# A change to a kernel

A Trainium2 kernel in raw Bass. Each change is traced through the code before it is run; then its result is given, and at the end why.

## The inputs

The reference program's inputs, by name, type and shape:

~~~text
x: float32 [8, 256, 256]
ctx_1024: float32 [8, 256, 256]
mask_SxS_bc0: bool [256, 256]
mask_BxSxS2_if1: int32 [8, 256, 256]
L0_xattn_Wq: float32 [256, 256]
L0_xattn_bq: float32 [256]
L0_xattn_Wk: float32 [256, 256]
L0_xattn_bk: float32 [256]
L0_xattn_Wv: float32 [256, 256]
L0_xattn_bv: float32 [256]
L0_xattn_gamma: float32 [256]
L0_xattn_beta: float32 [256]
L0_ffn_gate_w: float32 [8, 256]
L0_ffn_experts_gate_up: float32 [8, 704, 256]
L0_ffn_experts_down: float32 [8, 256, 352]
L0_ffn_shared_gate_w: float32 [704, 256]
L0_ffn_shared_up_w: float32 [704, 256]
L0_ffn_shared_down_w: float32 [256, 704]
L0_ffn_shared_expert_gate_w: float32 [1, 256]
L1_xattn_Wq: float32 [256, 256]
L1_xattn_Wk: float32 [256, 256]
L1_xattn_Wv: float32 [256, 256]
L1_xattn_hist_W: float32 [256, 512]
L1_xattn_hist_b: float32 [512]
L1_xattn_hist_ln_g: float32 [512]
L1_xattn_hist_ln_b: float32 [512]
L1_xattn_ctx_W1: float32 [512, 128]
L1_xattn_ctx_b1: float32 [128]
L1_xattn_ctx_W2: float32 [128, 1]
L1_xattn_ctx_b2: float32 [1]
L1_xattn_kg_W1: float32 [512, 256]
L1_xattn_kg_b1: float32 [256]
L1_xattn_kg_ln_g: float32 [256]
L1_xattn_kg_ln_b: float32 [256]
L1_xattn_kg_W2: float32 [256, 144]
L1_xattn_kg_b2: float32 [144]
L1_xattn_proj_W: float32 [256, 256]
L1_xattn_proj_b: float32 [256]
L1_ffn_Wg: float32 [256, 8]
L1_ffn_bg: float32 [8]
L1_ffn_W1: float32 [8, 256, 1024]
L1_ffn_b1: float32 [8, 1024]
L1_ffn_W2: float32 [8, 1024, 256]
L1_ffn_b2: float32 [8, 256]
L2_xattn_Wq: float32 [256, 256]
L2_xattn_bq: float32 [256]
L2_xattn_Wk: float32 [256, 256]
L2_xattn_bk: float32 [256]
L2_xattn_Wv: float32 [256, 256]
L2_xattn_bv: float32 [256]
L2_ffn_router_w0: float32 [256, 32]
L2_ffn_wg0: float32 [32, 256, 128]
L2_ffn_wu0: float32 [32, 256, 128]
L2_ffn_wd0: float32 [32, 128, 256]
L2_ffn_router_w1: float32 [256, 32]
L2_ffn_wg1: float32 [32, 256, 128]
L2_ffn_wu1: float32 [32, 256, 128]
L2_ffn_wd1: float32 [32, 128, 256]
L3_xattn_Wq: float32 [256, 256]
L3_xattn_bq: float32 [256]
L3_xattn_Wk: float32 [256, 256]
L3_xattn_bk: float32 [256]
L3_xattn_Wv: float32 [256, 256]
L3_xattn_bv: float32 [256]
L3_xattn_Wo: float32 [256, 256]
L3_xattn_bo: float32 [256]
L3_ffn_w_router: float32 [256, 32]
L3_ffn_w_gate: float32 [32, 256, 256]
L3_ffn_w_up: float32 [32, 256, 256]
L3_ffn_w_down: float32 [32, 256, 256]
~~~

## The kernel

This version passes the check below. Parts that the changes do not touch are left out, as marked.

~~~python
from contextlib import ExitStack
import concourse.bass as bass
from concourse import mybir
F32 = mybir.dt.float32
BF16 = mybir.dt.bfloat16
I32 = mybir.dt.int32
U32 = mybir.dt.uint32
U8 = mybir.dt.uint8
ALU = mybir.AluOpType
ACT = mybir.ActivationFunctionType
X = mybir.AxisListType.X
P = 128
B, SEQ, D = 8, 256, 256
TILES = B * SEQ // P
DC = D // P
QC = SEQ // P
HEADS, HD = 16, 16
GH = 4
# ... lines 19 to 24 left out
class Steps:
    def __init__(self, engine, semaphore):
        self.engine, self.semaphore, self.n = engine, semaphore, 0
    def done(self, instruction):
        instruction.then_inc(self.semaphore, 1)
        self.n = self.n + 1
        self.engine.wait_ge(self.semaphore, self.n)
class Core:
    def __init__(self, nc, whole):
        self.nc, self.whole = nc, whole
    def keep(self, name, shape, dtype=F32):
        return self.whole.enter_context(self.nc.sbuf_tensor(name, shape, dtype))
class Stage:
    def __init__(self, core, name):
        self.core, self.name, self.nc = core, name, core.nc
        self.stack = ExitStack()
# ... lines 41 to 48 left out
    def sb(self, name, shape, dtype=F32):
        return self.stack.enter_context(self.nc.sbuf_tensor(f"{self.name}_{name}", shape, dtype))
    def psum(self, name, shape, dtype=F32):
        return self.stack.enter_context(self.nc.psum_tensor(f"{self.name}_{name}", shape, dtype))
    def sem(self, name):
        self.sems.append(self.nc.alloc_semaphore(f"{self.name}_{name}"))
        return self.sems[-1]
# ... lines 56 to 59 left out
class RowNorm:
# ... lines 61 to 82 left out
    def scales(self, v, g):
# ... lines 84 to 86 left out
        v.scalar_tensor_tensor(self.shift[:, self.tiles(g)], self.mv[:, self.tiles(g), 0], -1.0,
                               self.rstd[:, self.tiles(g)], ALU.mult, ALU.mult).then_inc(self.scaled, 1)
    def row(self, act, t):
        act.wait_ge(self.scaled, t // self.group + 1)
        act.activation(self.xn[:, t, :], self.src[:, t, :], ACT.Identity, bias=self.shift[:, t:t + 1],
                       scale=self.rstd[:, t:t + 1]).then_inc(self.rows_ready, 1)
# ... lines 93 to 113 left out
def first_attention_stage(core, name, x, x_rows, xn, xnT, ctxT, w_dram, gain_bias, router_dram, logits, ident, ones, eps):
    W3 = 3 * DC * D
    GROUPS, GT = B // 2, 4
    with Stage(core, name) as s:
# ... lines 118 to 129 left out
        warm = s.sb("warm", [P, 2])
# ... lines 131 to 153 left out
        def bank_free(engine, norm, k):
            n = [m is norm and l == k for m, l in turns].index(True)
            if n:
                before, l = turns[n - 1]
                engine.wait_ge(before.columns_ready, l + 1)
# ... lines 159 to 267 left out
        def _(act):
# ... lines 269 to 296 left out
            for b in range(B + 2):
                if b < B:
# ... lines 299 to 301 left out
                    for qc in range(QC):
                        last = act.activation(probs[:, qc, :], ps_s[:, qc, :], ACT.Exp,
                                              bias=negmax[:, b % 2, qc:qc + 1], accum_out=total[:, b % 2, qc:qc + 1])
# ... lines 305 to 328 left out
        def _(v):
# ... lines 330 to 334 left out
            def place_value(b):
                v.wait_ge(v_projected, b + 1)
                if b >= 2:
                    v.wait_ge(mixed, b - 1)
                v.tensor_tensor(vv[:, b % 2, :, :], ps_v[:, :, :], bv[:, :].unsqueeze(1).to_broadcast([P, QC, D]),
                                ALU.add).then_inc(v_ready, 1)
# ... lines 341 to 351 left out
            def apply_post(g):
# ... lines 353 to 359 left out
                for t in range(GT * g, GT * (g + 1)):
                    v.scalar_tensor_tensor(x[:, t, :], row[:, t % GT, :], post.rstd[:, t:t + 1], x[:, t, :],
                                           ALU.mult, ALU.add).then_inc(summed, 1)
# ... lines 363 to 403 left out
class FirstRows:
# ... lines 405 to 413 left out
    def wait(self, engine, j):
        u = j % self.ahead
        engine.wait_ge(self.x_in[u], 16 * (self.past[u] + j // self.ahead + 1))
# ... lines 417 to 420 left out
def route_stage(core, name, lg, E, K, NT, tb, ones, xn, xn_dram, first, bias=None, capacity=None, factor=1.0,
                prefetch=None, late=None):
    NK, CH = TILES * K, 4
    with Stage(core, name) as s:
# ... lines 425 to 453 left out
            bias_sb = s.sb("bias", [P, E])
        block = s.block()
        @block.sync
        def _(sp):
            if bias is not None:
                sp.dma_start(bias_sb[:, :], bias.to_broadcast([P, E])).then_inc(bias_loaded, 16)
# ... lines 460 to 477 left out
        def _(act):
# ... lines 479 to 481 left out
            for c in range(NK // CH):
# ... lines 483 to 486 left out
                for n in range(0, CH, K):
                    last = act.activation(digits[:, c % 2, n:n + K, 1, :], tile_hot[:, c % 2, n:n + K, :], ACT.Copy,
                                          scale=float((CH * c + n) // K))
                last.then_inc(chunk_ready, 1)
        @block.tensor
        def _(pe):
            out = ps_tok[:, 0:2 * NT]
            pe.wait_ge(hot_ready, 1)
            flat = hot[:, :, :].rearrange("p t e -> p e t")
            pe.matmul(ps_all, tb.ones16[:, :], flat).then_inc(counted, 1)
            pe.matmul(ps_pos, tb.since[:, :], flat).then_inc(placed, 1)
# ... lines 498 to 505 left out
        def _(v):
# ... lines 507 to 518 left out
            v.tensor_tensor(ex[:, :, :], lg, over_e(top[:, :, 0]), ALU.subtract).then_inc(shifted, 1)
            v.tensor_tensor(ek[:, :, :], top[:, :, 0:K], top[:, :, 0:1].to_broadcast([P, TILES, K]),
                            ALU.subtract).then_inc(shifted, 1)
# ... lines 522 to 592 left out
            v.scalar_tensor_tensor(tb.token_of[:, 0:NT], ps_tok[:, NT:2 * NT], float(P), tokens[:, 0, :],
                                   ALU.mult, ALU.add).then_inc(token_ready, 1)
# ... lines 595 to 602 left out
def norm_route_stage(core, name, x, xn, xnT, router_dram, logits, ident, eps, prefetch):
    GT, PAIRS = 4, TILES // 2
    with Stage(core, name) as s:
        E = router_dram.shape[1] // DC
        router = s.sb("router", [P, DC, E])
        warm = s.sb("warm", [P, 1])
# ... lines 609 to 646 left out
def experts_stage(core, name, NT, rows, chunks, w_dram, tb, xn_dram, y_dram, ident, ones, biased=False, ahead=8,
# ... lines 648 to 652 left out
    with Stage(core, name) as s:
        w = s.sb("w", [P, ahead, W]) if early is None else early.w
        xg, xT = first.xg, s.sb("xT", [P, 2, DC, P])
        warm = s.sb("warm", [P, 1])
# ... lines 657 to 726 left out
        def _(act):
# ... lines 728 to 734 left out
            def nonlinear(j):
# ... lines 736 to 742 left out
                if biased:
                    for c in range(NF):
                        last = act.activation(h[:, p, c, :], ps_g[:, p, c * P:c * P + rows], ACT.Silu,
                                              bias=b1(u, c))
# ... lines 747 to 836 left out
def resident_experts_stage(core, name, NT, E, chunks, weights, slot, tb, first, xn_dram, y_dram, ident, ones,
# ... lines 838 to 843 left out
    with Stage(core, name) as s:
        xg, xT = first.xg, s.sb("xT", [P, 2, DC, P])
        warm = s.sb("warm", [P, 1])
# ... lines 847 to 944 left out
        def _(v):
# ... lines 946 to 956 left out
            def add_late(n):
# ... lines 958 to 962 left out
                v.scalar_tensor_tensor(late.x[:, t, :], late.rows[k][:, t, :], late.coef[:, n:n + 1], late.x[:, t, :],
                                       ALU.mult, ALU.add).then_inc(added, 1)
# ... lines 965 to 982 left out
def combine_norm_stage(core, name, K, tb, y_dram, x, xn, xnT, ident, eps, prefetch):
    GT, DEEP = 4, 8
    with Stage(core, name) as s:
        yg = s.sb("yg", [P, DEEP, K, D])
        warm = s.sb("warm", [P, 1])
# ... lines 988 to 1036 left out
def combine_store_stage(core, name, tb, y_dram, x, xn, out):
    GT = 4
    with Stage(core, name) as s:
# ... lines 1040 to 1050 left out
        def _(v):
            for g in range(TILES // GT):
# ... lines 1053 to 1055 left out
                for t in range(GT * g, GT * (g + 1)):
                    v.wait_ge(y_in[t], 16)
                    v.scalar_tensor_tensor(x[:, t, :], yg[:, t, :], tb.coef[:, t:t + 1], x[:, t, :],
                                           ALU.mult, ALU.add).then_inc(added, 1)
# ... lines 1060 to 1066 left out
def project_norm_stage(core, name, x, mixed, xn, xnT, w_dram, router_dram, logits, ident, eps):
    PAIRS, GT = TILES // 2, 4
    with Stage(core, name) as s:
        w, bias = s.sb("w", [P, DC * D]), s.sb("bias", [P, D])
# ... lines 1071 to 1073 left out
        warm = s.sb("warm", [P, 1])
# ... lines 1075 to 1082 left out
        def _(sp):
            sp.dma_start(bias[:, :], w_dram[0:1, DC * D:].to_broadcast([P, D])).then_inc(bias_loaded, 16)
# ... lines 1085 to 1087 left out
        def _(pool):
            pool.wait_ge(bias_loaded, 16)
            for k in range(PAIRS):
                pool.tensor_tensor(x[:, 2 * k:2 * k + 2, :], x[:, 2 * k:2 * k + 2, :],
                                   bias[:, :].unsqueeze(1).to_broadcast([P, 2, D]), ALU.add).then_inc(biased, 1)
# ... lines 1093 to 1161 left out
PLAIN, MASKED = range(2)
HALF = HEADS // 2
PIECES = 3
PRODUCTS = ((0, 0), (1, 0), (2, 0), (0, 1), (1, 1), (0, 2))
STACK = len(PRODUCTS) * HD
RUNS = tuple((HD * sum(range(n + 1, PIECES + 1)), n) for n in range(PIECES, 0, -1))
SLOTS = 4
LOOPS = 2 * B // SLOTS
VW = LANE
class HeadInputs:
    def __init__(self, s, w_dram, ctxT=None, mask=None, mask_type=I32):
        self.w_dram, self.ctxT, self.mask = w_dram, ctxT, mask
        WB = 3 * DC * D
        self.w, self.bv = s.sb("w", [P, WB + 2 * DC + D]), s.sb("bv", [P, D])
# ... lines 1176 to 1179 left out
    def load_mask(self, sp, b):
        sp.dma_start(self.mask_in[:, :, :].rearrange("p a n -> p (a n)"), self.mask[b * P:(b + 1) * P, :])\
            .then_inc(self.mask_loaded, 16)
# ... lines 1183 to 1185 left out
    def load_first(self, sp):
# ... lines 1187 to 1192 left out
        if self.mask is not None:
            self.load_mask(sp, 0)
def split_heads_stage(core, name, mode, xnT, inputs, dst, ident, ident16, ones):
    WB = 3 * DC * D
    ROUNDS = 2 * B
    masking = mode == MASKED
    stack_dmas = 2 * len(PRODUCTS)
    with Stage(core, name) as s:
        w, bv, ctx, ctx_loaded = inputs.w, inputs.bv, inputs.ctx, inputs.ctx_loaded
# ... lines 1202 to 1208 stand in the diff
        negmax, max_rest = s.sb("negmax", [P, HALF * QC]), s.sb("max_rest", [P, HALF * QC])
        max_pieces = s.sb("max_pieces", [P, P], BF16)
# ... lines 1211 to 1223 stand in the diff
        pieces_ready, scored, maxed, max_split, max_turned, rows_ready = (
            s.sem(n) for n in ("pieces_ready", "scored", "maxed", "max_split", "max_turned", "rows_ready"))
        stacked, max_placed = ([s.sem(f"{n}{r}") for r in range(SLOTS)] for n in ("stacked", "max_placed"))
        scoredT, exped, mixed, mixedT_ready, turned_back, taken, own = (
            s.sem(n) for n in ("scoredT", "exped", "mixed", "mixedT_ready", "turned_back", "taken", "own"))
        if masking:
            mask_in, mask_loaded = inputs.mask_in, inputs.mask_loaded
            mask_add = s.sb("mask_add", [P, 2, 2, QC * SEQ], BF16)
            masked = s.sb("masked", [P, 2, QC, SEQ])
            mask_ready, maskT_ready = s.sem("mask_ready"), s.sem("maskT_ready")
# ... lines 1234 to 1251 stand in the diff
        def fill_queries(engine, u):
            r = u % SLOTS
            engine.wait_ge(pieces_ready, u + 1)
# ... lines 1255 to 1268 stand in the diff
            def context(b):
# ... lines 1270 to 1283 stand in the diff
                if u + 3 < ROUNDS:
                    fill_queries(sp, u + 3)
                    fill_keys(sp, u + 3)
                if masking and u % 2 == 0 and u // 2 + 2 < B:
                    sp.wait_ge(maskT_ready, u // 2 + 2)
                    inputs.load_mask(sp, u // 2 + 2)
        @block.gpsimd
        def _(pool):
            pool.memset(vv[:, :, :, :, HD + 1:VW], 0.0)
            pool.memset(vv[:, :, :, :, HD:HD + 1], 1.0)
            pool.memset(max_pieces[:, PIECES * HALF * QC:], 0.0).then_inc(constants, 1)
            for u in range(SPLIT_BY_DVE, ROUNDS):
                split(pool, u)
        @block.tensor
        def _(pe):
            pe.wait_ge(w_loaded, 16)
            def project_query_key(u):
                b, p = divmod(u, 2)
                pe.wait_ge(ctx_loaded[b % 2], 16 * (b // 2 + 1))
                if u > 0:
                    pe.wait_ge(qk_taken, u)
                for c in range(DC):
                    pe.matmul(ps_qk[:, 0:SEQ], wq[:, c, p * P:(p + 1) * P], xnT[:, c, b * SEQ:(b + 1) * SEQ],
                              start=(c == 0), stop=(c == DC - 1))
                for c in range(DC):
                    last = pe.matmul(ps_qk[:, SEQ:2 * SEQ], wk[:, c, p * P:(p + 1) * P], ctx[:, b % 2, c, :],
                                     start=(c == 0), stop=(c == DC - 1))
                last.then_inc(projected, 1)
# ... lines 1312 to 1323 left out
            def score(u, h):
                n, r = HALF * u + h, u % SLOTS
                out = ps_m[:, h % 2, :]
                if h == 0:
                    pe.wait_ge(stacked[r], 16 * stack_dmas * (u // SLOTS + 1))
# ... lines 1329 to 1334 left out
            def turn_max(u):
                pe.wait_ge(max_split, u + 1)
                pe.wait_ge(v_placed, min(max(u + 2, 3), ROUNDS))
                pe.transpose(ps_r, max_pieces[:, :], ident16[:, :]).then_inc(max_turned, 1)
            def scoreT(u, h):
                n, r, b = HALF * u + h, u % SLOTS, u // 2
                out = ps_e[:, h % 2, :]
                if h == 0:
                    pe.wait_ge(rows_set, min(u // 2, 1) + 1)
                    pe.wait_ge(max_placed[r], 16 * (u // SLOTS + 1))
                    if masking:
                        pe.wait_ge(maskT_ready, b + 1)
# ... lines 1347 to 1386 left out
            for u in range(ROUNDS):
                if u + 4 < ROUNDS:
                    project_query_key(u + 4)
                for h in range(HALF):
                    scoreT(u, h)
                    if u + 2 < ROUNDS:
# ... lines 1393 to 1395 left out
                    if h == 2 and u + 1 < ROUNDS:
# ... lines 1397 to 1401 left out
                if u + 3 < ROUNDS:
                    project_value(u + 3, u + 2)
            mix(ROUNDS - 1, 1)
            turn_back(ROUNDS - 1)
        @block.scalar
        def _(act):
            act.activation(warm[:, :], ones[:, 0:1], ACT.Exp)
            def constant_rows(r0, r1):
                act.activation(stackK[STACK:STACK + PIECES, r0:r1, :, :].rearrange("a r j n -> a (r j n)"),
                               ones[STACK:STACK + PIECES, 0:1].to_broadcast([PIECES, (r1 - r0) * HALF * SEQ]),
                               ACT.Copy, scale=-1.0 if masking else 1.0).then_inc(rows_set, 1)
# ... lines 1413 to 1418 stand in the diff
                    act.wait_ge(turned_back, u)
                act.copy(mixedT[:, :], ps_o[:, :]).then_inc(mixedT_ready, 1)
            def place_max(u):
                r = u % SLOTS
                act.wait_ge(rows_ready, u + 1)
# ... lines 1424 to 1431 stand in the diff
            for u in range(ROUNDS):
                for h in range(HALF):
                    act.wait_ge(scoredT, HALF * u + h + 1)
# ... lines 1435 to 1440 stand in the diff
                        copy_max(u + 1)
                    if h == 3 and u + 1 < ROUNDS:
                        place_max(u + 1)
            copy_mixed(ROUNDS - 1)
        @block.vector
        def _(v):
# ... lines 1447 to 1461 stand in the diff
                if u == 0:
                    v.wait_ge(constants, 1)
                if u >= SLOTS:
                    v.wait_ge(mixed, 2 * (u - SLOTS) + 2)
                for tc in range(QC):
                    last = v.tensor_tensor(vv[:, r, tc, :, 0:HD],
                                           ps_v[:, tc * P:(tc + 1) * P].rearrange("p (j d) -> p j d", d=HD),
                                           bv[:, p * P:(p + 1) * P].rearrange("p (j d) -> p j d", d=HD), ALU.add)
                last.then_inc(v_placed, 1)
            def make_mask(which, b, ready):
                v.tensor_scalar(mask_add[:, which, b % 2, :], mask_in[:, which, :], 0.0, NEG_BIG,
                                ALU.is_equal, ALU.mult).then_inc(ready, 1)
            def masked_max(u, h):
# ... lines 1475 to 1480 left out
                for qc in range(QC):
                    m = QC * h + qc
                    last = v.tensor_tensor_reduce(out=masked[:, h % 2, qc, :],
                                                  in0=ps_m[:, h % 2, qc * SEQ:(qc + 1) * SEQ],
                                                  in1=mask_add[:, 0, b % 2, qc * SEQ:(qc + 1) * SEQ], scale=1.0,
# ... lines 1486 to 1488 left out
            def row_max(u, h):
                if masking:
                    return masked_max(u, h)
                v.wait_ge(scored, HALF * u + h + 1)
                v.tensor_reduce(negmax[:, QC * h:QC * (h + 1)],
                                ps_m[:, h % 2, :].rearrange("p (k n) -> p k n", k=QC), X,
                                ALU.max, negate=True).then_inc(maxed, 1)
            def split_max(u):
# ... lines 1497 to 1500 left out
                steps.done(v.tensor_tensor(max_rest[:, :], negmax[:, :], max_piece[0], ALU.subtract))
                steps.done(v.tensor_copy(max_piece[1], max_rest[:, :]))
                v.tensor_tensor(max_piece[2], max_rest[:, :], max_piece[1], ALU.subtract).then_inc(max_split, 1)
            def finish(u):
                b, p = divmod(u, 2)
                v.wait_ge(turned_back, u + 1)
                for n in range(2):
                    out = ps_b[:, n * SEQ:(n + 1) * SEQ].rearrange("p (q j d) -> p q j d", q=QC, j=GH)
                    last = v.reciprocal(inv[:, :, n * GH:(n + 1) * GH], out[:, :, :, HD])
                steps.done(last)
                for n in range(2):
                    out = ps_b[:, n * SEQ:(n + 1) * SEQ].rearrange("p (q j d) -> p q j d", q=QC, j=GH)
                    last = v.tensor_tensor(mixed_sb[:, :, n * GH:(n + 1) * GH, :], out[:, :, :, 0:HD],
                                           inv[:, :, n * GH:(n + 1) * GH].unsqueeze(3).to_broadcast([P, QC, GH, HD]),
                                           ALU.mult)
# ... lines 1516 to 1518 left out
                got = mixed_sb[:, :, :, :].rearrange("p q j d -> p q (j d)")
                if masking:
                    v.tensor_tensor(to, to, got, ALU.add)
                else:
                    v.tensor_copy(to, got)
            if masking:
# ... lines 1525 to 1551 stand in the diff
                    if masking and h == 2 and u % 2 == 0 and u // 2 + 1 < B:
                        make_mask(1, u // 2 + 1, maskT_ready)
                    if masking and h == 2 and u % 2 == 1 and (u + 3) // 2 < B:
                        v.wait_ge(mask_loaded, 16 * ((u + 3) // 2 + 1))
                        make_mask(0, (u + 3) // 2, mask_ready)
                    if h == 5 and u > 0:
                        finish(u - 1)
            finish(ROUNDS - 1)
def conv_heads_stage(core, name, xnT, inputs, dst, ident, ident16, ones, kernels):
    WB = 3 * DC * D
    ALL = SLOTS * HALF
    stack_dmas = 2 * len(PRODUCTS)
    def at(i, r):
        return i + r // SLOTS, r % SLOTS
    with Stage(core, name) as s:
        w, w_loaded, ctx, ctx_loaded = inputs.w, inputs.w_loaded, inputs.ctx, inputs.ctx_loaded
# ... lines 1568 to 1574 stand in the diff
        shifts, band = s.sb("shifts", [P, TAPS, P + 2]), s.sb("band", [P, 2, TAPS, P + 2])
        taps = s.sb("taps", [P, 2, HALF, TAPS * TAPS])
        sT = s.sb("sT", [P, 2, QC, SEQ + 2])
        mixes = s.sb("mixes", [P, 2, QC, SEQ])
        probs, probsT = s.sb("probs", [P, 2, QC, SEQ]), s.sb("probsT", [P, HALF, QC * SEQ])
        mixedT = s.sb("mixedT", [P, QC * SEQ])
        least = s.sb("least", [P, 2, QC])
        inv = s.sb("inv", [P, QC, HALF])
        mixed_sb = s.sb("mixed_sb", [P, QC, HALF, HD])
        warm = s.sb("warm", [P, 1])
        ps_s, ps_c, ps_t = (s.psum(n, [P, 2, 512]) for n in ("ps_s", "ps_c", "ps_t"))
        ps_p, ps_o = s.psum("ps_p", [P, 512]), s.psum("ps_o", [P, 512])
        sp_passed, split_steps = s.sem("sp_passed"), s.sem("split_steps")
        projected, v_projected, qk_taken, v_placed, pieces_ready = (
            s.sem(n) for n in ("projected", "v_projected", "qk_taken", "v_placed", "pieces_ready"))
# ... lines 1590 to 1595 left out
        stacked = [s.sem(f"stacked{r}") for r in range(SLOTS)]
        block = s.block()
        def heads(i, r, lags):
            for h in range(HALF):
                for lag, step in lags:
                    H = HALF * r + h - lag
                    if not (isinstance(i, int) and ALL * i + H < 0):
                        step(i + H // ALL, H % ALL)
                yield h
        @block.sync
        def _(sp):
            for b in range(2):
# ... lines 1608 to 1614 stand in the diff
                if not (isinstance(i, int) and u < SLOTS):
# ... lines 1616 to 1623 stand in the diff
                passed()
                sp.dma_start(ctx[:, (r // 2 + 1) % 2, :, :], xnT[:, :, dyn(b, SEQ)])\
                    .then_inc(ctx_loaded[(r // 2 + 1) % 2], 16)
            def sequence(i, r, more):
                stack(i, r)
# ... lines 1629 to 1636 stand in the diff
                sequence(i, 2, True)
            sequence(LOOPS - 1, 0, True)
            sequence(LOOPS - 1, 2, False)
        @block.tensor
        def _(pe):
            for credit in (turned, mixed, convolved):
                pe.sem_inc(credit, 2)
            pe.wait_ge(w_loaded, 16)
            def project_query_key(i, r):
# ... lines 1646 to 1648 left out
                if not (isinstance(i, int) and u < 5):
                    pe.wait_ge(taken, u - 4)
                for n, weights in enumerate((wq, wk)):
# ... lines 1652 to 1654 left out
                last.then_inc(projected, 1)
            def project_value(i, r):
                b, p = 2 * i + r // 2, r % 2
                pe.wait_ge(ctx_loaded[(r // 2) % 2], 16 * (i + 1))
                pe.wait_ge(qk_taken, SLOTS * i + r + 1)
# ... lines 1660 to 1665 left out
            def score(i, H):
                r, h, n = H // HALF, H % HALF, ALL * i + H
                if h == 0:
                    pe.wait_ge(stacked[r], 16 * stack_dmas * (i + 1))
# ... lines 1670 to 1750 left out
        def _(act):
# ... lines 1752 to 1754 left out
            def place_values(i, r):
# ... lines 1756 to 1759 left out
                act.copy(vv[:, r, :, :, 0:HD], ps_p[:, 0:QC * P].rearrange("p (t j d) -> p t j d", t=QC, d=HD))\
                    .then_inc(v_placed, 1)
            def exponential(i, H):
# ... lines 1763 to 1765 left out
                for qc in range(QC):
                    last = act.activation(probs[:, h % 2, qc, :], mixes[:, h % 2, qc, :], ACT.Exp,
                                          bias=least[:, h % 2, qc:qc + 1], scale=-1.0)
# ... lines 1769 to 1774 left out
            def copy_mixed(i, r):
                u = SLOTS * i + r
                act.wait_ge(mixed, 2 * u + 4)
                if not (isinstance(i, int) and u == 0):
                    act.wait_ge(turned_back, u)
                act.copy(mixedT[:, :], ps_o[:, :]).then_inc(mixedT_ready, 1)
            def loop(i, projections):
                for r in range(SLOTS):
                    for h in heads(i, r, ((0, exponential), (1, copy_turned))):
                        if h == 2 and not (isinstance(i, int) and SLOTS * i + r == 0):
# ... lines 1785 to 1792 stand in the diff
            loop(LOOPS - 1, 1)
            copy_turned(LOOPS - 1, ALL - 1)
            copy_mixed(LOOPS - 1, SLOTS - 1)
        @block.gpsimd
        def _(pool):
            pool.memset(vv[:, :, :, :, HD + 1:VW], 0.0)
            pool.memset(vv[:, :, :, :, HD:HD + 1], 1.0)
# ... lines 1800 to 1807 left out
            with pool.Fori(0, LOOPS) as i:
                for r in range(SLOTS):
# ... lines 1810 to 1815 left out
                    for h in range(HALF):
                        pool.wait_ge(convolved, HALF * u + h + 1)
                        pool.sem_inc(band_free, 1)
                        for dq in range(TAPS):
                            last = pool.tensor_scalar(band[:, h % 2, dq, :], shifts[:, 0, :],
                                                      taps[:, r % 2, h, dq * TAPS:dq * TAPS + 1], None, ALU.mult)
                        last.then_inc(band_begun, 1)
        @block.vector
        def _(v):
# ... lines 1825 to 1827 left out
            v.tensor_scalar(keepT[:, :, :].rearrange("p k n -> p (k n)"), mask_in[:, 1, :], -1.0, 1.0,
                            ALU.mult, ALU.add).then_inc(own, 1)
            v.tensor_scalar(mask_add[:, :, :].rearrange("p k n -> p (k n)"), mask_in[:, 0, :], -NEG_BIG, None, ALU.mult)\
# ... lines 1831 to 1835 left out
            def split(i, r, part):
                u, p = SLOTS * i + r, r % 2
                flat = lambda t: t.rearrange("p a n -> p (a n)")
                if part == 0:
                    v.wait_ge(projected, u + 1)
                    v.tensor_scalar(qk[:, 0, :], ps_p[:, 0:SEQ], w[:, WB + p:WB + p + 1], -HD ** -0.5,
                                    ALU.add, ALU.mult)
                    v.tensor_scalar(qk[:, 1, :], ps_p[:, SEQ:], w[:, WB + DC + p:WB + DC + p + 1], None,
# ... lines 1844 to 1862 stand in the diff
                v.wait_ge(scored, n + 1)
                v.wait_ge(convolved, n + 1)
                v.tensor_tensor(sT[:, h % 2, :, 1:SEQ + 1], ps_s[:, h % 2, :].rearrange("p (k n) -> p k n", k=QC),
                                keepT[:, :, :], ALU.mult).then_inc(masked, 1)
                if h == 7 and not (isinstance(i, int) and n < HALF):
                    finish(i + (H // HALF - 1) // SLOTS, (H // HALF - 1) % SLOTS)
            def widen_band(i, H):
                r, h, n = H // HALF, H % HALF, ALL * i + H
                v.wait_ge(band_begun, n + 1)
                for d in range(1, TAPS):
                    for dq in range(TAPS):
                        out, tap = band[:, h % 2, dq, :], dq * TAPS + d
                        last = v.scalar_tensor_tensor(out, shifts[:, d, :], taps[:, r % 2, h, tap:tap + 1], out,
                                                      ALU.mult, ALU.add)
# ... lines 1877 to 1879 left out
            def row_max(i, H):
                h, n = H % HALF, ALL * i + H
                v.wait_ge(convolved, n + 3)
                v.wait_ge(exped, n + 1)
                v.sem_inc(rows_passed, 1)
                for qc in range(QC):
                    last = v.tensor_tensor_reduce(out=mixes[:, h % 2, qc, :], in0=ps_c[:, h % 2, qc * SEQ:(qc + 1) * SEQ],
                                                  in1=mask_add[:, qc, :], scale=1.0, scalar=-NEG_BIG,
                                                  op0=ALU.add, op1=ALU.min, accum_out=least[:, h % 2, qc:qc + 1])
                last.then_inc(maxed, 1)
# ... lines 1890 to 1922 left out
def shared_kernels_stage(core, name, xnT, gate_logit, w_dram, x, ctxT, a, ident, ones, eps, tb, kernels):
# ... lines 1924 to 1927 left out
    CC = C // P
# ... lines 1929 to 1933 left out
    with Stage(core, name) as s:
# ... lines 1935 to 2124 left out
        def _(act):
# ... lines 2126 to 2138 left out
            def first_layer(k):
# ... lines 2140 to 2142 left out
                act.activation(a1[:, k % 2, :], ps_c[:, 0:2 * P], ACT.Gelu, bias=b1).then_inc(a1_ready, 1)
            def tail(slot):
# ... lines 2145 to 2147 left out
                elif slot == S_KG:
                    act.wait_ge(relay, KG_VAR)
                    act.activation(k_work[:, 0:1], k_mv[:, 1:2], ACT.Sqrt, bias=eps[0:B, :]).then_inc(relay, 1)
# ... lines 2151 to 2156 left out
            for slot in range(SLOT_N):
# ... lines 2158 to 2161 left out
                if slot == B:
                    act.wait_ge(aggregated, 1)
                    act.activation(std[:, :], mv[:, :, 1], ACT.Sqrt, bias=eps).then_inc(std_ready, 1)
# ... lines 2165 to 2170 left out
        def _(v):
# ... lines 2172 to 2196 left out
            def normalise(k):
                for t in (2 * k, 2 * k + 1):
                    if t >= 4:
                        v.wait_ge(gelued, t - 3)
                    v.scalar_tensor_tensor(row[:, t % 4, :], z[:, t, :], mv[:, t, 0:1], gb[:, 0, :],
                                           ALU.subtract, ALU.mult).then_inc(centred, 1)
                for t in (2 * k, 2 * k + 1):
                    v.wait_ge(centred, t + 1)
                    v.scalar_tensor_tensor(row[:, t % 4, :], row[:, t % 4, :], rstd[:, t:t + 1], gb[:, 1, :],
                                           ALU.mult, ALU.add).then_inc(normed, 1)
# ... lines 2207 to 2216 left out
            def tail(slot):
                if slot == S_COLUMNS - 1:
# ... lines 2219 to 2225 left out
                    v.tensor_tensor(pool_w[:, :, :], pool_w[:, :, :],
                                    pool_n[:, 2, :].unsqueeze(2).to_broadcast([1, B, SEQ]), ALU.mult).then_inc(relay, 1)
# ... lines 2228 to 2237 left out
                elif slot == S_TURN:
                    v.wait_ge(relay, POOLED_TURNED)
                    got = ps_a[:, 1, :].rearrange("p (c g l) -> p c g l", c=CC, g=GH)
# ... lines 2241 to 2256 left out
                elif slot == S_TAPS:
# ... lines 2258 to 2265 left out
                    v.tensor_tensor(taps[:, :, :], taps[:, :, :], over_taps(2), ALU.mult).then_inc(relay, 1)
# ... lines 2267 to 2301 left out
def build(nc, ins, outs, stages=99):
    i = ins
    with ExitStack() as whole:
        core = Core(nc, whole)
# ... lines 2306 to 2353 left out
        with Stage(core, "layer1") as layer1:
# ... lines 2355 to 2357 left out
            inputs = HeadInputs(layer1, i["heads1"], mask=i["mask1"], mask_type=U8)
# ... lines 2359 to 2363 left out
        with Stage(core, "rows1") as rows:
            first = FirstRows(rows, ahead=4)
            route_stage(core, "route1", logits[:, :, 0:8], 8, 1, NT, tb, ones, xn, xn_dram, first,
                        bias=i["router_bias1"])
            experts_stage(core, "experts1", NT, P, [P] * 8, i["experts1"], tb, xn_dram, y_dram, ident, ones,
                          biased=True, ahead=4, first=first)
        with Stage(core, "layer2") as layer2:
            inputs = HeadInputs(layer2, i["heads2"], i["ctxT"], i["mask2"])
# ... lines 2372 to 2390 left out
        with Stage(core, "layer3") as layer3:
            inputs = HeadInputs(layer3, i["heads3"], i["ctxT"])
# ... lines 2393 to 2424 left out
        E, _, F = gate.shape
# ... lines 2426 to 2433 left out
    I = g("L0_ffn_experts_down").shape[2]
# ... lines 2435 to 2487 left out
~~~

## The check

Each version is built for the chip and then run in the instruction-level simulator with its race detector on. The run must end, and the outputs must be finite and agree with the reference within bounds. A version can fail by a data race, a semaphore race, a deadlock, NaN or inf, wrong values, a read of memory that it has not written, or a refusal by the build. The simulator fills memory that was never written with NaN and refuses most reads of bytes that still belong to an earlier tile.

## Change 1, to the kernel above

~~~diff
--- before.py
+++ after.py
@@ -1202,7 +1202,7 @@
         w_loaded, bv_loaded = inputs.w_loaded, inputs.bv_loaded
         wq, wk, wv = (w[:, n * DC * D:(n + 1) * DC * D].rearrange("p (c n) -> p c n", c=DC) for n in range(3))
         qk, rest = s.sb("qk", [P, 2, SEQ]), s.sb("rest", [P, 2, SEQ])
-        pieces = s.sb("pieces", [P, 2, PIECES, 2, SEQ], BF16)
+        pieces = s.sb("pieces", [P, SLOTS, PIECES, 2, SEQ], BF16)
         stackQ, stackK = (s.sb(n, [P, SLOTS, HALF, SEQ], BF16) for n in ("stackQ", "stackK"))
         vv = s.sb("v", [P, SLOTS, QC, HALF, VW])
         probsT = s.sb("probsT", [P, HALF, QC * SEQ])
@@ -1211,13 +1211,14 @@
         max_rows = s.sb("max_rows", [PIECES * HALF * QC, P], BF16)
         mixedT = s.sb("mixedT", [P, QC * SEQ])
         inv, mixed_sb = s.sb("inv", [P, QC, HALF]), s.sb("mixed_sb", [P, QC, HALF, HD])
-        warm = s.sb("warm", [P, 1])
+        warm, scaled_bias = s.sb("warm", [P, 1]), s.sb("scaled_bias", [P, DC])
         max_piece = [max_pieces[:, n * HALF * QC:(n + 1) * HALF * QC] for n in range(PIECES)]
         ps_m, ps_e = s.psum("ps_m", [P, 2, 512]), s.psum("ps_e", [P, 2, 512])
         ps_qk, ps_o, ps_b = (s.psum(n, [P, 512]) for n in ("ps_qk", "ps_o", "ps_b"))
         ps_vr = s.psum("ps_vr", [P, 512])
         ps_v, ps_r = ps_vr[:, 0:QC * P], ps_vr[:, QC * P:QC * P + P // 2].bitcast(BF16)
-        split_steps, qk_free, rows_set = (s.sem(n) for n in ("split_steps", "qk_free", "rows_set"))
+        v_split, pool_split, qk_free, rows_set, bias_scaled = (
+            s.sem(n) for n in ("v_split", "pool_split", "qk_free", "rows_set", "bias_scaled"))
         constants = s.sem("constants")
         projected, v_projected, qk_taken, v_placed = (s.sem(n) for n in
                                                       ("projected", "v_projected", "qk_taken", "v_placed"))
@@ -1234,18 +1235,21 @@
         block = s.block()
         flat = lambda t: t.rearrange("p a n -> p (a n)")
         def split(engine, u):
+            steps, n = (v_split, u) if u < SPLIT_BY_DVE else (pool_split, u - SPLIT_BY_DVE)
             engine.wait_ge(qk_taken, u + 1)
-            if u > 1:
-                engine.wait_ge(stacked[(u - 2) % SLOTS], 16 * stack_dmas * ((u - 2) // SLOTS + 1))
-            got = pieces[:, u % 2]
-            engine.tensor_copy(flat(got[:, 0, :, :]), flat(qk[:, :, :])).then_inc(split_steps, 1)
-            engine.wait_ge(split_steps, 3 * u + 1)
+            if u >= SLOTS:
+                engine.wait_ge(stacked[u % SLOTS], 16 * stack_dmas * (u // SLOTS))
+            got = pieces[:, u % SLOTS]
+            engine.tensor_copy(flat(got[:, 0, :, :]), flat(qk[:, :, :])).then_inc(steps, 1)
+            engine.wait_ge(steps, 3 * n + 1)
+            if u > 0:
+                engine.wait_ge(pieces_ready, u)
             engine.tensor_tensor(flat(rest[:, :, :]), flat(qk[:, :, :]), flat(got[:, 0, :, :]), ALU.subtract)\
-                .then_inc(split_steps, 1)
-            engine.wait_ge(split_steps, 3 * u + 2)
+                .then_inc(steps, 1)
+            engine.wait_ge(steps, 3 * n + 2)
             engine.sem_inc(qk_free, 1)
-            engine.tensor_copy(flat(got[:, 1, :, :]), flat(rest[:, :, :])).then_inc(split_steps, 1)
-            engine.wait_ge(split_steps, 3 * u + 3)
+            engine.tensor_copy(flat(got[:, 1, :, :]), flat(rest[:, :, :])).then_inc(steps, 1)
+            engine.wait_ge(steps, 3 * n + 3)
             engine.tensor_tensor(flat(got[:, 2, :, :]), flat(rest[:, :, :]), flat(got[:, 1, :, :]),
                                  ALU.subtract).then_inc(pieces_ready, 1)
         SPLIT_BY_DVE = 2
@@ -1255,14 +1259,14 @@
             if u >= SLOTS:
                 engine.wait_ge(scoredT, HALF * (u - SLOTS + 1))
             for n, (a, _) in enumerate(PRODUCTS):
-                engine.dma_start(stackQ[n * HD:(n + 1) * HD, r, :, :], pieces[:, u % 2, a, 0, :]).then_inc(stacked[r], 16)
+                engine.dma_start(stackQ[n * HD:(n + 1) * HD, r, :, :], pieces[:, r, a, 0, :]).then_inc(stacked[r], 16)
         def fill_keys(engine, u):
             r = u % SLOTS
             engine.wait_ge(pieces_ready, u + 1)
             if u >= SLOTS:
                 engine.wait_ge(scoredT, HALF * (u - SLOTS + 1))
             for n, (_, a) in enumerate(PRODUCTS):
-                engine.dma_start(stackK[n * HD:(n + 1) * HD, r, :, :], pieces[:, u % 2, a, 1, :]).then_inc(stacked[r], 16)
+                engine.dma_start(stackK[n * HD:(n + 1) * HD, r, :, :], pieces[:, r, a, 1, :]).then_inc(stacked[r], 16)
         BY_BOTH = 2
         @block.sync
         def _(sp):
@@ -1270,14 +1274,14 @@
                 sp.wait_ge(v_projected, 2 * (b - 2) + 2)
                 inputs.load_context(sp, b)
             for u in range(3):
-                if u == 2:
-                    context(2)
                 fill_queries(sp, u)
                 if u >= BY_BOTH:
                     fill_keys(sp, u)
-            if masking:
-                sp.wait_ge(maskT_ready, 1)
-                inputs.load_mask(sp, 1)
+                if u == 0:
+                    context(2)
+                if u == 1 and masking:
+                    sp.wait_ge(maskT_ready, 1)
+                    inputs.load_mask(sp, 1)
             for u in range(ROUNDS):
                 if u % 2 and (u + 5) // 2 < B:
                     context((u + 5) // 2)
@@ -1413,6 +1417,17 @@
             def copy_max(u):
                 act.wait_ge(max_turned, u + 1)
                 act.copy(max_rows[:, :], ps_r[0:PIECES * HALF * QC, :]).then_inc(rows_ready, 1)
+            def take_query_key(u):
+                p = u % 2
+                act.wait_ge(projected, u + 1)
+                if u == 0:
+                    act.wait_ge(bias_scaled, 1)
+                else:
+                    act.wait_ge(qk_free, u)
+                act.activation(qk[:, 0, :], ps_qk[:, 0:SEQ], ACT.Identity, bias=scaled_bias[:, p:p + 1],
+                               scale=HD ** -0.5)
+                act.activation(qk[:, 1, :], ps_qk[:, SEQ:], ACT.Identity, bias=w[:, WB + DC + p:WB + DC + p + 1])\
+                    .then_inc(qk_taken, 1)
             def copy_mixed(u):
                 act.wait_ge(mixed, 2 * u + 2)
                 if u > 0:
@@ -1424,8 +1439,12 @@
                 act.dma_start(stackQ[STACK:STACK + PIECES, r, :, :].rearrange("a j (q n) -> a (j q) n", q=QC),
                               max_rows[:, :]).then_inc(max_placed[r], 16)
             constant_rows(0, SLOTS // 2)
-            for u in range(BY_BOTH):
-                fill_keys(act, u)
+            take_query_key(0)
+            take_query_key(1)
+            fill_keys(act, 0)
+            take_query_key(2)
+            fill_keys(act, 1)
+            take_query_key(3)
             constant_rows(SLOTS // 2, SLOTS)
             copy_max(0)
             place_max(0)
@@ -1435,6 +1454,8 @@
                     if u > 0:
                         act.wait_ge(mixed, 2 * (u - 1) + h // GH + 1)
                     act.activation(probsT[:, h, :], ps_e[:, h % 2, :], ACT.Exp).then_inc(exped, 1)
+                    if h == 0 and u + 4 < ROUNDS:
+                        take_query_key(u + 4)
                     if h == 1 and u > 0:
                         copy_mixed(u - 1)
                     if h == 2 and u + 1 < ROUNDS:
@@ -1447,15 +1468,7 @@
             steps = Steps(v, own)
             v.wait_ge(w_loaded, 16)
             v.wait_ge(bv_loaded, 16)
-            def take_query_key(u):
-                p = u % 2
-                v.wait_ge(projected, u + 1)
-                if u > 0:
-                    v.wait_ge(qk_free, u)
-                v.tensor_scalar(qk[:, 0, :], ps_qk[:, 0:SEQ], w[:, WB + p:WB + p + 1], HD ** -0.5,
-                                ALU.add, ALU.mult)
-                v.tensor_scalar(qk[:, 1, :], ps_qk[:, SEQ:], w[:, WB + DC + p:WB + DC + p + 1], None,
-                                ALU.add).then_inc(qk_taken, 1)
+            v.tensor_scalar(scaled_bias[:, :], w[:, WB:WB + DC], HD ** -0.5, None, ALU.mult).then_inc(bias_scaled, 1)
             def place_value(u):
                 r, p = u % SLOTS, u % 2
                 v.wait_ge(v_projected, u + 1)
@@ -1525,27 +1538,23 @@
                 v.wait_ge(mask_loaded, 16)
                 make_mask(0, 0, mask_ready)
                 make_mask(1, 0, maskT_ready)
-            for u in range(4):
-                take_query_key(u)
-                if u < SPLIT_BY_DVE:
-                    split(v, u)
-                if u > 0:
-                    place_value(u - 1)
+            for u in range(SPLIT_BY_DVE):
+                split(v, u)
+            for u in range(3):
+                place_value(u)
             for h in range(HALF):
                 row_max(0, h)
             split_max(0)
+            for h in range(HALF):
+                row_max(1, h)
             if masking:
                 v.wait_ge(mask_loaded, 32)
                 make_mask(0, 1, mask_ready)
-            for h in range(HALF):
-                row_max(1, h)
             for u in range(ROUNDS):
                 if 0 < u and u + 2 < ROUNDS:
                     place_value(u + 2)
                 if u + 1 < ROUNDS:
                     split_max(u + 1)
-                if u + 4 < ROUNDS:
-                    take_query_key(u + 4)
                 for h in range(HALF):
                     if u + 2 < ROUNDS:
                         row_max(u + 2, h)
@@ -1568,7 +1577,7 @@
         mask_in, masks_loaded = inputs.mask_in, inputs.mask_loaded
         wq, wk, wv = (w[:, n * DC * D:(n + 1) * DC * D].rearrange("p (c n) -> p c n", c=DC) for n in range(3))
         qk, rest = s.sb("qk", [P, 2, SEQ]), s.sb("rest", [P, 2, SEQ])
-        pieces = s.sb("pieces", [P, PIECES, 2, SEQ], BF16)
+        pieces = s.sb("pieces", [P, SLOTS, PIECES, 2, SEQ], BF16)
         stackQ, stackK = (s.sb(n, [STACK, SLOTS, HALF, SEQ], BF16) for n in ("stackQ", "stackK"))
         vv = s.sb("v", [P, SLOTS, QC, HALF, VW])
         keepT, mask_add = s.sb("keepT", [P, QC, SEQ]), s.sb("mask_add", [P, QC, SEQ])
@@ -1608,7 +1617,7 @@
                 sp.dma_start(ctx[:, b, :, :], xnT[:, :, b * SEQ:(b + 1) * SEQ]).then_inc(ctx_loaded[b], 16)
             def passed():
                 sp.sem_inc(sp_passed, 1)
-            def stack(i, r):
+            def stack(i, r, keys=True):
                 u = SLOTS * i + r
                 sp.wait_ge(pieces_ready, u + 1)
                 passed()
@@ -1616,8 +1625,10 @@
                     sp.wait_ge(scored, HALF * (u - SLOTS + 1))
                     passed()
                 for n, (a, b) in enumerate(PRODUCTS):
-                    sp.dma_start(stackQ[n * HD:(n + 1) * HD, r, :, :], pieces[:, a, 0, :]).then_inc(stacked[r], 16)
-                    sp.dma_start(stackK[n * HD:(n + 1) * HD, r, :, :], pieces[:, b, 1, :]).then_inc(stacked[r], 16)
+                    sp.dma_start(stackQ[n * HD:(n + 1) * HD, r, :, :], pieces[:, r, a, 0, :]).then_inc(stacked[r], 16)
+                    if keys:
+                        sp.dma_start(stackK[n * HD:(n + 1) * HD, r, :, :], pieces[:, r, b, 1, :])\
+                            .then_inc(stacked[r], 16)
             def context(i, r):
                 b = 2 * i + r // 2 + 1
                 sp.wait_ge(v_projected, 2 * (b - 1))
@@ -1629,8 +1640,8 @@
                 if more:
                     context(i, r)
                 stack(i, r + 1)
-            stack(0, 0)
-            stack(0, 1)
+            stack(0, 0, keys=False)
+            stack(0, 1, keys=False)
             sequence(0, 2, True)
             with sp.Fori(1, LOOPS - 1) as i:
                 sequence(i, 0, True)
@@ -1785,8 +1796,14 @@
                             copy_mixed(*at(i, r - 1))
                         if h == 3 and r < projections:
                             place_values(*at(i, r + 3))
+            def fill_keys(r):
+                act.wait_ge(pieces_ready, r + 1)
+                for n, (_, a) in enumerate(PRODUCTS):
+                    act.dma_start(stackK[n * HD:(n + 1) * HD, r, :, :], pieces[:, r, a, 1, :]).then_inc(stacked[r], 16)
             for r in range(3):
                 place_values(0, r)
+                if r < 2:
+                    fill_keys(r)
             loop(0, SLOTS)
             with act.Fori(1, LOOPS - 1) as i:
                 loop(i, SLOTS)
@@ -1844,19 +1861,19 @@
                                     ALU.add).then_inc(qk_taken, 1)
                 elif part == 1:
                     v.wait_ge(qk_taken, u + 1)
-                    if not (isinstance(i, int) and u == 0):
-                        v.wait_ge(stacked[(r - 1) % SLOTS], 16 * stack_dmas * (i + (r - 1) // SLOTS + 1))
-                    v.tensor_copy(flat(pieces[:, 0, :, :]), flat(qk[:, :, :])).then_inc(split_steps, 1)
+                    if not (isinstance(i, int) and u < SLOTS):
+                        v.wait_ge(stacked[r], 16 * stack_dmas * i)
+                    v.tensor_copy(flat(pieces[:, r, 0, :, :]), flat(qk[:, :, :])).then_inc(split_steps, 1)
                 elif part == 2:
                     v.wait_ge(split_steps, 3 * u + 1)
-                    v.tensor_tensor(flat(rest[:, :, :]), flat(qk[:, :, :]), flat(pieces[:, 0, :, :]), ALU.subtract)\
+                    v.tensor_tensor(flat(rest[:, :, :]), flat(qk[:, :, :]), flat(pieces[:, r, 0, :, :]), ALU.subtract)\
                         .then_inc(split_steps, 1)
                 elif part == 3:
                     v.wait_ge(split_steps, 3 * u + 2)
-                    v.tensor_copy(flat(pieces[:, 1, :, :]), flat(rest[:, :, :])).then_inc(split_steps, 1)
+                    v.tensor_copy(flat(pieces[:, r, 1, :, :]), flat(rest[:, :, :])).then_inc(split_steps, 1)
                 elif part == 4:
                     v.wait_ge(split_steps, 3 * u + 3)
-                    v.tensor_tensor(flat(pieces[:, 2, :, :]), flat(rest[:, :, :]), flat(pieces[:, 1, :, :]),
+                    v.tensor_tensor(flat(pieces[:, r, 2, :, :]), flat(rest[:, :, :]), flat(pieces[:, r, 1, :, :]),
                                     ALU.subtract).then_inc(pieces_ready, 1)
             def drop_masked(i, H):
                 h, n = H % HALF, ALL * i + H
~~~

### Trace

1. Hunks in order.
 - `split_heads_stage`: `pieces` grows from 2 to SLOTS=4 slots.
 - New `scaled_bias` [P,2]. `split_steps` becomes `v_split`/`pool_split`, and `bias_scaled` is added.
 - `split`: per-engine step counts, slot `u % SLOTS`, a new wait on `pieces_ready`, and a changed wait on `stacked`.
 - `fill_queries`/`fill_keys` read slot `r`.
 - SP prologue: `context(2)` and `load_mask(sp, 1)` move.
 - ACT gains `take_query_key`, called four times in the prologue and at `h == 0`.
 - DVE loses `take_query_key`, gains `scaled_bias`, and its prologue is reordered.
 - `conv_heads_stage`: `pieces` gets 4 slots, ACT fills keys for r=0,1, and `split` waits on `stacked[r]`.

2. Slots of `pieces`. `split(u)` writes slot u%4 after `engine.wait_ge(stacked[u % SLOTS], 16 * stack_dmas * (u // SLOTS))`. With stack_dmas=12, u=4 waits for 192 on `stacked[0]`, which is six query and six key DMAs of round 0 in full. u=7 waits for 192 on `stacked[3]`; u=15 waits for 576 on `stacked[3]`, three earlier fills. The increments of round u on that semaphore need `pieces_ready >= u+1`, which follows this wait, so a later fill cannot meet the count early. The Trainium skill warns, on its DMA page, that two in-flight DMAs sharing a semaphore fill each other's count. Here only the full total is awaited, so that trap does not apply.

3. Step counts. DVE has u=0,1 with n=u: `v_split` reaches 1,2,3 and then 4,5,6, and the waits are 3n+1, 3n+2, 3n+3. Pool has n=u-2 and starts `pool_split` at 1 for u=2; u=15 has n=13 and waits 40, 41, 42. Each semaphore has one incrementing engine.

4. Could `rest` be overwritten across engines? Pool's split(2) writes `rest` after `pieces_ready >= 2`, which DVE raises on its last read of `rest` in split(1). Between u=0 and u=1 the same line waits for 1. Increments of `pieces_ready` are therefore serial, DVE 1 and 2 and then Pool 3 onward, and a wait cannot be met by the wrong one.

5. `qk` and its new writer. ACT's take(u) waits `qk_free >= u`. `engine.sem_inc(qk_free, 1)` follows `wait_ge(steps, 3 * n + 2)`, the completion of the subtraction that last reads `qk`. The first copy was already waited on by 3n+1. The third increment comes from Pool split(2), which needs `qk_taken >= 3`, which needs `qk_free >= 2`; the order is forced. Readers wait `qk_taken`, attached to the second activation. The Trainium skill states that ScalarE's queue is strict FIFO, and the passing code's `probs` loop likewise signals only on the last activation.

6. Operands of the activations. Old arithmetic: (ps + b)·0.25. New: ps·0.25 + b·0.25, with HD**-0.5 = 0.25 exactly. `scaled_bias` is w[:, WB:WB+2]·0.25, matching the old columns WB+p for p=0,1. The key bias column WB+DC+p is unchanged. ACT reads `scaled_bias` and `w` after `bias_scaled >= 1`, and DVE raises that after `w_loaded`; later rounds follow in program order. ScalarE may read PSUM and write SBUF. Identity with pointer bias is already used in `RowNorm.row`.

7. Bank of `ps_qk`. PE writes round u after `qk_taken >= u`; ACT reads after `projected >= u+1`. No printed DVE line touches this tile any more, so the two engines alternate.

8. Does the prologue hang? ACT: take(0), take(1), fill_keys(0), take(2), fill_keys(1), take(3). Take(1) needs `qk_free`=1 from DVE split(0), which needs only take(0). Fill_keys(0) needs `pieces_ready`=1. Take(2) needs split(1)'s second step, fill_keys(1) its end. Take(3) needs Pool split(2), which needs take(2) and `pieces_ready`=2. DVE places value 0 after split(1); the old order also put it after take(1) and split(1). Places 1 and 2 no longer depend on takes 2 and 3, so DVE demands less. The PE prologue is left out. The old DVE performed all four takes before `row_max(0)`, so PE must issue the four projections before a score that needs a row maximum. Score(1) cannot precede them. No cycle appears.

9. SP order. fill_queries(0), then `context(2)` waiting `v_projected >= 2`: value(1) may need place(0), which needs split(1) and take(1), none of which wait on SP. Then fill_queries(1), then `maskT_ready >= 1`, raised by DVE before its splits. `load_mask(1)` overwrites `mask_in` after both make_mask calls of b=0.

10. Mask move. `row_max(1, h)` now precedes `make_mask(0, 1, ...)`. u=1 gives b=0, so it reads `mask_add[:, 0, 0]`; the moved write is slot 1, first needed by row_max(2) in the loop. Lines of `masked_max` are partly left out, but b=0 is ready.

11. Main loop. At u=0 PE projects round 4 before scoreT(0,0); ACT after exp h=0 takes round 4 with `qk_free >= 4` from Pool split(3), which now has no `stacked` wait. Then Pool split(4) needs `stacked[0]` 192, already done for score(0). At u=1 PE waits `qk_taken` 5, available. At u=11 take(15) is the last; the guard stops u=12.

12. Conv: the wait on `stacked[(r-1)...]` used to prove that round u-1's part 4 had read `rest`. Is its loss a race? Part 2 first waits `split_steps >= 3u+1`, raised by part 1's copy, which DVE issued after part 4 of u-1. VectorE's queue is strict FIFO by the same skill statement, and the waited copy sits behind the old reader, so part 2's write comes after it. Part 1's own slot is guarded by 192·i on `stacked[r]`.

13. Conv key fills on ACT. place_values(0,0), fill_keys(0), place_values(0,1), fill_keys(1), place_values(0,2). Fill_keys(0) needs part 4 of round 0. The old waits forced that before part 1 of round 1; the most it could follow is part 0 of round 1, which needs at most place_values(0,0), already issued ahead. The same holds for r=1. SP with `keys=False` issues 6 DMAs, ACT 6, and `stacked[r]` reaches 192 as PE expects. Round 2 on keeps both on SP.

14. Space: +6144 bytes in one stage and +9216 in the other; the whole sum cannot be formed from the printed lines.

15. Nothing found is a fault. The riskiest new access is `rest` shared by DVE and Pool, closed by `engine.wait_ge(pieces_ready, u)`; in the conv stage the counterpart is closed by the `split_steps` wait. Residual doubt lies in unseen prologues and in space. The forecast is a pass.

Verdict before the run: it passes the check (chance of passing: 83 in 100).

### Result

The version passed the check. It also gave the right result on a Trainium2 chip.

## Why change 1 passed

A near version failed with a data race:

~~~text
RaceCondition: Single-core race (core 0)
WRITE(heads2_rest) without proper synchronization with prior op READ(heads2_rest) which is DVE instruction #2400, but this WRITE is only synchronized with DVE instructions through #2398.
Prior Instruction I-18359 : DVE TensorTensor wait:S[heads2_pieces_ready]>=1 out=[dt.bfloat16@heads2_pieces_set+2560:[[6144, 128], [1, 512]]] in=[dt.float32@heads2_rest_set:[[512, 128], [1, 512]], dt.bfloat16@heads2_pieces_set+2048:[[6144, 128], [1, 512]]] op=AluOpType.subtract  update:S[heads2_pieces_ready]++1
[cut]
~~~

From that version to this one:

~~~diff
--- before.py
+++ after.py
@@ -1243,4 +1243,6 @@
             engine.tensor_copy(flat(got[:, 0, :, :]), flat(qk[:, :, :])).then_inc(steps, 1)
             engine.wait_ge(steps, 3 * n + 1)
+            if u > 0:
+                engine.wait_ge(pieces_ready, u)
             engine.tensor_tensor(flat(rest[:, :, :]), flat(qk[:, :, :]), flat(got[:, 0, :, :]), ALU.subtract)\
                 .then_inc(steps, 1)
@@ -1249,6 +1251,4 @@
             engine.tensor_copy(flat(got[:, 1, :, :]), flat(rest[:, :, :])).then_inc(steps, 1)
             engine.wait_ge(steps, 3 * n + 3)
-            if u > 0:
-                engine.wait_ge(pieces_ready, u)
             engine.tensor_tensor(flat(got[:, 2, :, :]), flat(rest[:, :, :]), flat(got[:, 1, :, :]),
                                  ALU.subtract).then_inc(pieces_ready, 1)
~~~

The easiest place to break is the single `rest` tile, handed, as before the change, from DVE's `split(1)` to Pool's `split(2)` while `qk_free` is raised early, before `split(1)` has finished reading `rest`. In the earlier kernel `take_query_key(2)` ran on DVE after `split(1)`, so `qk_taken` at 3 also stood behind that read. ACT now does the take, and `qk_free` at 2 proves only that the second step of `split(1)` is done. What holds it is `engine.wait_ge(pieces_ready, u)`, placed before the subtraction that writes `rest`: for u=2 it needs the increment on `split(1)`'s last reader.

The near version had the same wait two compute instructions later, after the write. Its message names the reader I-18359: it waits `heads2_pieces_ready` at 1, and its output offset 2560 is slot 1 (1536) plus piece 2 (1024), so it is `split(1)`'s final subtraction. The writer is not named, but every printed write of this `rest` is in `split`, and the next one after that read is Pool's `split(2)`, synchronized with DVE only through #2398, short of #2400. The deciding rule comes from the code and the message: a write on another engine must be ordered after the completion of the last reader, for example by a wait for a semaphore raised by that reader, or by a later compute instruction on the reader's engine as `qk_taken` was in the earlier kernel.

The trace in hindsight. The forecast was right. Step 4 decided it, naming `rest`, both engines and the line that closes it; step 5 places `qk_free` after the second step of `split`, but does not say that the old take on DVE had covered this read. Step 15 calls the sharing of `rest` by DVE and Pool a new access; the earlier kernel already ran `split` on Pool from round 2, and what changed is the ordering that covered it.

Step 14 is false in one number: "+6144 bytes in one stage" counts two slots of 3072 but omits `scaled_bias`, `[P, DC]` in F32, 8 bytes, so 6152 before any padding. The conv figure of 9216 is right.

Steps 8, 11 and 13 lean partly on left-out PE and place-value lines. The pass settles space and the unseen prologue order for this build.

To carry over. When a producer moves to another engine, list every ordering its old program order gave for free, and check that a shared scratch tile's next write waits on the completion of its last reader, not on an earlier release.
